# A change to a kernel

A Trainium2 kernel in raw Bass. Each change is traced through the code before it is run; then its result is given, and at the end why.

## The inputs

The reference program's inputs, by name, type and shape:

~~~text
x: float32 [128, 64, 256]
adj: float32 [64, 64]
L0_gnn_W1: float32 [512, 256]
L0_gnn_b1: float32 [512]
L0_gnn_g1: float32 [512]
L0_gnn_be1: float32 [512]
L0_gnn_W2: float32 [256, 512]
L0_gnn_b2: float32 [256]
L0_gnn_g2: float32 [256]
L0_gnn_be2: float32 [256]
L1_gnn_Wc: float32 [256, 256]
L1_gnn_bc: float32 [256]
L1_gnn_g1: float32 [256]
L1_gnn_be1: float32 [256]
L1_gnn_Wq: float32 [256, 256]
L1_gnn_Wk: float32 [256, 256]
L1_gnn_Wv: float32 [256, 256]
L1_gnn_Wo: float32 [256, 256]
L1_gnn_bo: float32 [256]
L1_gnn_g2: float32 [256]
L1_gnn_be2: float32 [256]
L1_gnn_W1: float32 [256, 512]
L1_gnn_b1: float32 [512]
L1_gnn_W2: float32 [512, 256]
L1_gnn_b2: float32 [256]
L1_gnn_g3: float32 [256]
L1_gnn_be3: float32 [256]
L2_gnn_Wg0: float32 [256, 256]
L2_gnn_bg0: float32 [256]
L2_gnn_Wg1: float32 [256, 256]
L2_gnn_bg1: float32 [256]
L2_gnn_Wih: float32 [4, 1024, 256]
L2_gnn_Whh: float32 [4, 1024, 256]
L2_gnn_bih: float32 [4, 1024]
L2_gnn_bhh: float32 [4, 1024]
L3_gnn_W: float32 [256, 256]
L3_gnn_a: float32 [512, 1]
~~~

## The kernel

This version passes the check below. Parts that the changes do not touch are left out, as marked.

~~~python
from contextlib import ExitStack
import concourse.bass as bass
from concourse import mybir
F32 = mybir.dt.float32
F16 = mybir.dt.float16
ALU = mybir.AluOpType
ACT = mybir.ActivationFunctionType
AX = mybir.AxisListType
P = 128
BATCH, NODES, DIM = 128, 64, 256
HID = 2 * DIM
HEADS = 4
# ... lines 13 to 15 left out
KT = DIM // P
HT = HID // P
TILE = 512
BLK = TILE // P
TILE_BATCHES = TILE // NODES
TILES = BATCH * NODES // TILE
STREAMS = 2
ROUNDS = TILES // STREAMS
BANKS = 4
EPS = 1e-5
WSCALE = 256.0
UNSCALE = 1.0 / WSCALE
# ... lines 28 to 34 left out
UNIT = 1024
def weight_places():
    at, place = 0, {}
# ... lines 38 to 44 left out
COLS = [("b1", HT), ("g1", HT), ("be1", HT), ("b2", KT), ("g2", KT), ("be2", KT), ("l1_b1", HT),
        ("bih", SKIPS * GATES // P), ("bhh", SKIPS * GATES // P), ("a", 2 * KT)]
ROWS = ["bc", "g1", "be1", "bo", "g2", "be2", "b2", "g3", "be3", "bg0", "bg1"]
def col_places():
    at, place = 0, {}
    for name, n in COLS:
        place[name] = (at, n)
# ... lines 52 to 57 stand in the diff
GATE_I, GATE_F, GATE_G, GATE_O = range(4)
NORMS = 7
LN_L0, LN_G1, LN_G2, LN_G3, LN_L1, LN_L2, LN_L3 = range(NORMS)
def cell_width(c):
    p = CELLS[c][0]
    return TILE // 2 if p == 1 else TILE_BATCHES * (NODES // p)
def cell_tokens(buf, c):
    p, step, first = CELLS[c]
    if first is not None:
        return buf[:, :, first:first + TILE // 2]
    windows = NODES // p
    return buf.rearrange("q k (b t) -> q k b t", t=NODES)[:, :, :, step:step + (windows - 1) * p + 1:p]
def like_cell(ap, c):
    p, _, first = CELLS[c]
    return ap if first is not None else ap.rearrange("q k (b w) -> q k b w", b=TILE_BATCHES)
def is_last_step(c):
    return CELLS[c][1] == CELLS[c][0] - 1
def build(nc, x, adj, adj_t, wpack, w3t, cols, rows, out):
    ctx = ExitStack()
    with ctx:
        def sb(name, shape, dt=F32):
            return ctx.enter_context(nc.sbuf_tensor(name, shape, dt))
        def sem(name):
            return ctx.enter_context(nc.semaphore(name))
# ... lines 82 to 101 left out
        xa = [sb(f"xa_{s}", [P, BLK, DIM]) for s in range(STREAMS)]
        t = [sb(f"t_{s}", [P, BLK, DIM]) for s in range(STREAMS)]
        x1 = [sb(f"x1_{s}", [P, BLK, DIM]) for s in range(STREAMS)]
        xb = [sb(f"xb_{s}", [P, BLK, DIM]) for s in range(STREAMS)]
        hl_a = [sb(f"hl_a_{s}", [P, 2, KT, TILE], F16) for s in range(STREAMS)]
        hl_b = [sb(f"hl_b_{s}", [P, 2, KT, TILE], F16) for s in range(STREAMS)]
        pool_mem = [sb(f"pool_mem_{s}", [P, 5 * KT * TILE]) for s in range(STREAMS)]
        stats = [sb(f"stats_{s}", [P, BLK, 6]) for s in range(STREAMS)]
        mv = [sb(f"mv_{s}", [P, BLK, 2]) for s in range(STREAMS)]
        ve = [sb(f"ve_{s}", [P, BLK]) for s in range(STREAMS)]
# ... lines 112 to 118 stand in the diff
        bnst1 = sb("bnst1", [P, HT, TILES, 6])
        bnst2 = sb("bnst2", [P, KT, TILES, 6])
        ps = [ctx.enter_context(nc.psum_tensor(f"ps_{s}", [P, BANKS, 512], F32)) for s in range(STREAMS)]
        h_dram = nc.dram_tensor("h_scratch", [TILES, P, HT, TILE], F32, kind="Internal").ap()
        o_dram = nc.dram_tensor("o_scratch", [TILES, P, KT, TILE], F32, kind="Internal").ap()
        x_tiles = x.rearrange("(r s b2 b) n d -> r s (b n) b2 d", r=ROUNDS, s=STREAMS, b=P // NODES)
        out_tiles = out.rearrange("(r s b2 b) n d -> r s (b n) b2 d", r=ROUNDS, s=STREAMS, b=P // NODES)
        h_tiles = h_dram.rearrange("(r s) p m n -> r s p m n", s=STREAMS)
        o_tiles = o_dram.rearrange("(r s) p m n -> r s p m n", s=STREAMS)
        def weight(name, k, c0, n):
            at, width = W_AT[name]
            a = at + k * width + c0
            return w_hi[:, a:a + n], w_lo[:, a:a + n]
# ... lines 132 to 138 left out
        def product(o, l, r, first, last):
            nc.tensor.matmul(o, l[0], r[0], start=first, stop=False, skip_group_check=True)
            nc.tensor.matmul(o, l[0], r[1], start=False, stop=False, skip_group_check=True)
            return nc.tensor.matmul(o, l[1], r[0], start=False, stop=last, skip_group_check=True)
        def zeros_like(ap):
            z = zero[:, 0:1]
            while len(z.shape) < len(ap.shape):
                z = z.unsqueeze(1)
            return z.broadcast_to(list(ap.shape))
# ... lines 148 to 152 left out
        with ExitStack() as pctx:
# ... lines 154 to 189 left out
            WA = ps[1][:, 0, 0:2 * KT]
# ... lines 191 to 333 left out
                def store(s, n):
                    sp.wait_ge(hid_out[s], n * HT + 1)
                    sp.dma_start(h_tiles[bass.ds(n - 1, 1), s].rearrange("o p m n -> (o p) m n"), hid[s])\
                        .then_inc(hid_stored[s], 16)
# ... lines 338 to 422 left out
                nc.vector.tensor_tensor(bn1[:, 0, :], vecs("g1"), small[:, 24:24 + HT], ALU.mult).then_inc(bn_step, 1)
# ... lines 424 to 432 left out
        with ExitStack() as pctx:
            def psems(name):
                return [pctx.enter_context(nc.semaphore(f"{name}_{s}")) for s in range(STREAMS)]
# ... lines 436 to 446 left out
                def store(s, n):
                    sp.wait_ge(o_out[s], n * KT + 1)
                    sp.dma_start(o_tiles[bass.ds(n - 1, 1), s].rearrange("o p m n -> (o p) m n"), act_in[s][:, :, :])\
                        .then_inc(o_stored[s], 16)
# ... lines 451 to 486 left out
                def high(s, n):
                    pool.wait_ge(o_ps[s], n)
                    for m in range(HT):
                        pool.wait_ge(rel[s], n * HT - (HT - 1 - m))
                        nc.gpsimd.tensor_tensor(hl[s][m // KT][:, 0, m % KT, :], hid[s][:, m, :],
                                                zero[:, 0:1].broadcast_to([P, TILE]), ALU.add).then_inc(rel_hi[s], 1)
# ... lines 493 to 499 left out
            def _(dve):
# ... lines 501 to 504 left out
                def low(s, n):
                    for m in range(HT):
                        dve.wait_ge(rel_hi[s], n * HT - (HT - 1 - m))
                        nc.vector.tensor_tensor(hl[s][m // KT][:, 1, m % KT, :], hid[s][:, m, :],
                                                hl[s][m // KT][:, 0, m % KT, :], ALU.subtract).then_inc(rel_lo[s], 1)
# ... lines 510 to 529 left out
                nc.vector.tensor_tensor(bn2[:, 0, :], vecs("g2"), small[:, 24:24 + KT], ALU.mult).then_inc(bn_step, 1)
                dve.wait_ge(bn_step, KT + 2)
                nc.vector.tensor_tensor(small[:, 32:32 + KT], m_v[:, :, 0], bn2[:, 0, :], ALU.mult).then_inc(bn_step, 1)
# ... lines 533 to 535 left out
            def _(pe):
                def second(s, n):
                    pe.wait_ge(o_out[s], n * KT - KT + 1)
                    for k in range(HT):
                        pe.wait_ge(rel_lo[s], n * HT - (HT - 1 - k))
                        half = hl[s][k // KT]
                        for m in range(KT):
                            mm = product(ps[s][:, m, :], weight("l0_w2", k, m * P, P),
                                         (half[:, 0, k % KT, :], half[:, 1, k % KT, :]), k == 0, k == HT - 1)
                    mm.then_inc(o_ps[s], 1)
# ... lines 546 to 548 left out
        with ExitStack() as pctx:
            def psems(name):
                return [pctx.enter_context(nc.semaphore(f"{name}_{s}")) for s in range(STREAMS)]
            x_in, o_in, out_stored, banks_free = (psems(n) for n in ("x_in", "o_in", "out_stored", "banks_free"))
            y_ok, y_ps = psems("y_ok"), psems("y_ps")
# ... lines 554 to 557 left out
            scaled_ok, shifted_ok, pre_ok, x1_ok, x2_ok = (
                psems(n) for n in ("scaled_ok", "shifted_ok", "pre_ok", "x1_ok", "x2_ok"))
            q_ps, k_ps, v_ps, q_ok, k_ok, v_ok = (psems(n) for n in ("q_ps", "k_ps", "v_ps", "q_ok", "k_ok", "v_ok"))
# ... lines 561 to 563 left out
            gate_ps, gate_ok, ig_ok, fc_ok, c_ok, tanh_ok, h_ok, h_hi, h_lo = (
                psems(n) for n in ("gate_ps", "gate_ok", "ig_ok", "fc_ok", "c_ok", "tanh_ok", "h_ok", "h_hi", "h_lo"))
            hf_ps, wh_ps, wh_ok, s_ps, s1_ok, e_ok, lrelu_ok, emask_ok, enmax_ok, eexp_ok, einv_ok, att_ps, att_t, av_ps = (
                psems(n) for n in ("hf_ps", "wh_ps", "wh_ok", "s_ps", "s1_ok", "e_ok", "lrelu_ok", "emask_ok", "enmax_ok",
                                   "eexp_ok", "einv_ok", "att_ps", "att_t", "av_ps"))
            XP, X1T, OT, X2T, XBT, H0, H1, XCT = range(8)
            FEATS = 8
# ... lines 571 to 576 stand in the diff
                return n * each - (each - 1 - j)
            GATE_LIST = [[GATE_I, GATE_G, GATE_O] if CELLS[c][1] == 0 else [GATE_I, GATE_G, GATE_F, GATE_O]
                         for c in range(NCELL)]
            GATE_AT = [sum(len(g) for g in GATE_LIST[:c]) for c in range(NCELL)]
            NGATE = sum(len(g) for g in GATE_LIST)
            STEPPED = [c for c in range(NCELL) if CELLS[c][1] > 0]
# ... lines 583 to 596 left out
            gates = [m[:, 0:2048].rearrange("p (g n) -> p g n", g=4) for m in mem]
            cell_c = [m[:, 2048:2560] for m in mem]
            cell_t = [m[:, 2560:3072] for m in mem]
            cell_h = [m[:, 3072:3584] for m in mem]
            cell_hl = [m[:, 3584:4096].bitcast(F16).rearrange("p (c n) -> p c n", c=2) for m in mem]
            state = [m[:, 4096:5120].rearrange("p (k n) -> p k n", k=KT) for m in mem]
            state_hl = feat_dst[H1]
# ... lines 604 to 608 left out
            xc = x1
            block = pctx.enter_context(nc.Block())
            @block.sync
            def _(sp):
                def load_o(s, r):
                    sp.dma_start(act_in[s][:, :, :], o_tiles[bass.ds(r, 1), s].rearrange("o p m n -> (o p) m n"))\
                        .then_inc(o_in[s], 16)
                def load_x(s, r):
                    sp.dma_start(xa[s][:, :, :], x_tiles[bass.ds(r, 1), s].rearrange("o p b d -> (o p) b d"))\
                        .then_inc(x_in[s], 16)
                def store(s, n):
# ... lines 620 to 637 stand in the diff
                    sp.wait_ge(out_stored[s], 16 * ROUNDS + 1)
            @block.tensor
            def _(pe):
                def turn_y(s, n):
                    pe.wait_ge(banks_free[s], n)
                    pe.wait_ge(y_ok[s], n * KT)
                    for f in range(KT):
                        for b in range(BLK):
                            mm = nc.tensor.transpose(by_token(s, 0)[:, b, f * P:(f + 1) * P],
                                                     act_in[s][:, f, b * P:(b + 1) * P], ident[:, :])
                    mm.then_inc(y_ps[s], 1)
                def chebyshev(s, n):
                    pe.wait_ge(ln_out[s], at(n, NORMS, LN_L0))
                    for f in range(KT):
                        for b in range(BLK):
                            mm = nc.tensor.matmul(by_feature(s, feat_bank[XP])[:, f, b * P:(b + 1) * P],
                                                  xa[s][:, b, f * P:(f + 1) * P], cheb_t[:, :], start=True, stop=True)
                    mm.then_inc(feat_ps[s], 1)
                def dense(s, src, name, bank):
                    kts = src.shape[2]
                    for b in range(BLK):
                        for k in range(kts):
                            mm = product(by_token(s, bank)[:, b, :],
# ... lines 661 to 663 left out
                def conv(s, n):
                    pe.wait_ge(feat_lo[s], at(n, FEATS, XP))
                    dense(s, hl_a[s][:, :, :, :], "wc", 0).then_inc(hc_ps[s], 1)
                def turn(s, src, j):
                    for f in range(KT):
                        for b in range(BLK):
                            mm = nc.tensor.transpose(by_feature(s, feat_bank[j])[:, f, b * P:(b + 1) * P],
                                                     src[s][:, b, f * P:(f + 1) * P], ident[:, :])
                    mm.then_inc(feat_ps[s], 1)
# ... lines 673 to 689 stand in the diff
                        if b == 2:
                            pe.wait_ge(v_ok[s], n)
                        for h in range(HEADS):
                            d = slice(h % 2 * HEAD_DIM, h % 2 * HEAD_DIM + HEAD_DIM)
                            mm = nc.tensor.matmul(score(s, b, h), q[s][d, h // 2, b * P:(b + 1) * P],
                                                  kk[s][d, h // 2, b * P:(b + 1) * P], start=True, stop=True)
                            if b % 2 == 1 and h >= HEADS - 2:
                                mm.then_inc(score_ps[s], 1)
                def turn_probs(s, n):
                    for b in range(BLK):
# ... lines 700 to 702 left out
                        for h in range(HEADS):
                            mm = nc.tensor.transpose(ps[s][:, SCORE_BANK[b], h * P:(h + 1) * P], prob[s][:, b, h, :],
                                                     ident[:, :])
                        mm.then_inc(prob_ps[s], 1)
                def attend(s, n):
                    pe.wait_ge(prob_t[s], n * BLK)
                    for b in range(BLK):
                        for h in range(HEADS):
                            d = slice(h % 2 * HEAD_DIM, h % 2 * HEAD_DIM + HEAD_DIM)
                            mm = nc.tensor.matmul(ps[s][d, feat_bank[OT] + h // 2, b * P:(b + 1) * P],
                                                  vv[s][:, b, h * HEAD_DIM:(h + 1) * HEAD_DIM], prob_tr[s][:, b, h, :],
                                                  start=True, stop=True)
                    mm.then_inc(feat_ps[s], 1)
                def attn_out(s, n):
                    pe.wait_ge(feat_lo[s], at(n, FEATS, OT))
                    dense(s, hl_a[s][:, :, :, :], "wo", 2).then_inc(wo_ps[s], 1)
# ... lines 719 to 721 left out
                def mlp_up(s, n):
                    pe.wait_ge(feat_lo[s], at(n, FEATS, X2T))
# ... lines 724 to 735 left out
                def gcn_dense(s, n, j):
                    pe.wait_ge(feat_lo[s], at(n, FEATS, (XBT, H0)[j]))
                    dense(s, (hl_a, hl_b)[j][s][:, :, :, :], ("wg0", "wg1")[j], 2).then_inc(wg_ps[s], 1)
# ... lines 739 to 745 left out
                def cell(s, n, c):
# ... lines 747 to 764 left out
                    if step > 0:
                        pe.wait_ge(h_lo[s], at(n, NCELL, c - 1))
                        for j, g in enumerate(GATE_LIST[c]):
# ... lines 768 to 773 left out
                            mm.then_inc(gate_ps[s], 1)
                def turn_state(s, n):
                    pe.wait_ge(h_ok[s], n * NCELL)
                    pe.wait_ge(gate_ok[s], n * NGATE)
                    for f in range(KT):
                        for b in range(BLK):
                            mm = nc.tensor.transpose(by_token(s, 0)[:, b, f * P:(f + 1) * P],
                                                     state[s][:, f, b * P:(b + 1) * P], ident[:, :])
                    mm.then_inc(hf_ps[s], 1)
                def turn_xc(s, n):
                    pe.wait_ge(ln_out[s], at(n, NORMS, LN_L2))
                    turn(s, xc, XCT)
                def gat_dense(s, n):
                    pe.wait_ge(feat_lo[s], at(n, FEATS, XCT))
                    src = hl_b[s]
# ... lines 789 to 791 left out
                    for b in range(BLK):
                        for k in range(KT):
                            mm = product(ps[s][:, 3, b:b + 1],
                                         (src[:, 0, k, b * P:(b + 1) * P], src[:, 1, k, b * P:(b + 1) * P]),
                                         (wa1[:, 0, k:k + 1], wa1[:, 1, k:k + 1]), k == 0, k == KT - 1)
                    mm.then_inc(s_ps[s], 1)
                    dense(s, src[:, :, :, :], "w3", 0).then_inc(wh_ps[s], 1)
                def turn_att(s, n):
                    pe.wait_ge(eexp_ok[s], n)
                    for b in range(BLK):
                        mm = nc.tensor.transpose(ps[s][:, 2, b * P:(b + 1) * P], att[s][:, b, :], ident[:, :])
                    mm.then_inc(att_ps[s], 1)
                def gat_mix(s, n):
                    pe.wait_ge(wh_ok[s], n)
                    pe.wait_ge(att_t[s], n)
                    for b in range(BLK):
# ... lines 808 to 829 stand in the diff
                    act.wait_ge(o_in[s], n * 16)
                    for m in range(KT):
                        nc.scalar.activation(act_in[s][:, m, :], act_in[s][:, m, :], ACT.Identity,
                                             bias=bn2[:, 1, m:m + 1], scale=bn2[:, 0, m:m + 1]).then_inc(y_ok[s], 1)
                def ln_apply(s, n, j, dst):
                    act.wait_ge(ln_nmr[s], at(n, NORMS, j))
                    for b in range(BLK):
                        op = nc.scalar.activation(dst[s][:, b, :], t[s][:, b, :], ACT.Identity, bias=nmr[s][:, b:b + 1],
                                                  scale=rstd[s][:, b:b + 1])
                    op.then_inc(ln_out[s], 1)
                def high(s, n, j):
# ... lines 841 to 850 stand in the diff
                    for b in range(BLK):
                        act.wait_ge(nmax_ok[s], at(n, BLK, b))
                        for h in range(HEADS):
# ... lines 854 to 857 left out
                def take_probs(s, n):
                    for b in range(BLK):
                        act.wait_ge(prob_ps[s], at(n, BLK, b))
                        nc.scalar.copy(prob_tr[s][:, b, :, :], ps[s][:, SCORE_BANK[b], :]
                                       .rearrange("p (h n) -> p h n", h=HEADS)).then_inc(prob_t[s], 1)
                def gelus(s, n):
                    for m in range(HT):
                        act.wait_ge(w1_ps[s], at(n, HT, m))
                        nc.scalar.activation(gelu[s][:, m, :], ps[s][:, HID_BANK[m], :], ACT.Gelu, bias=vec("l1_b1", m),
                                             scale=UNSCALE).then_inc(gelu_ok[s], 1)
                def cell(s, n, c):
                    p = CELLS[c][0]
# ... lines 870 to 875 stand in the diff
                            bias = ((p - 1) * 4 + g) * KT + m
                            op = nc.scalar.activation(gates[s][:, g, m * w:(m + 1) * w], ps[s][:, g, m * w:(m + 1) * w],
                                                      ACT.Tanh if g == GATE_G else ACT.Sigmoid,
                                                      bias=lstm_b[:, bias:bias + 1], scale=UNSCALE)
                        op.then_inc(gate_ok[s], 1)
                    act.wait_ge(c_ok[s], at(n, NCELL, c))
                    nc.scalar.activation(cell_t[s][:, 0:KT * w], cell_c[s][:, 0:KT * w], ACT.Tanh).then_inc(tanh_ok[s], 1)
                def take_wh(s, n):
                    act.wait_ge(wh_ps[s], n)
                    nc.scalar.activation(wh[s], by_token(s, 0), ACT.Copy, scale=UNSCALE).then_inc(wh_ok[s], 1)
                def gat_exps(s, n):
                    act.wait_ge(enmax_ok[s], n)
                    for b in range(BLK):
                        op = nc.scalar.activation(att[s][:, b, :], att[s][:, b, :], ACT.Exp, bias=smax[s][:, b:b + 1],
                                                  accum_out=ssum[s][:, b:b + 1])
                    op.then_inc(eexp_ok[s], 1)
# ... lines 892 to 926 stand in the diff
                    pool.wait_ge(ln_ve[s], at(n, NORMS, j))
                    nc.gpsimd.tensor_tensor(rstd[s][:, :], ve[s][:, :], nhalf[:, 0:BLK], ALU.pow).then_inc(ln_rstd[s], 1)
                def scale(s, n, j, name):
                    pool.wait_ge(ln_out[s], at(n, NORMS, j))
                    nc.gpsimd.tensor_tensor(t[s][:, :, :], t[s][:, :, :], row_of(name), ALU.mult).then_inc(scaled_ok[s], 1)
                def x1_bias(s, n):
                    pool.wait_ge(x1_ok[s], n)
                    pool.wait_ge(out_stored[s], n * 16 - 15)
                    nc.gpsimd.tensor_tensor(xb[s][:, :, :], x1[s][:, :, :], row_of("bo"), ALU.add).then_inc(pre_ok[s], 1)
                def probs(s, n):
                    for b in range(BLK):
                        pool.wait_ge(inv_ok[s], at(n, BLK, b))
                        nc.gpsimd.tensor_tensor(prob[s][:, b, :, :], prob[s][:, b, :, :],
                                                ssum[s][:, b * HEADS:(b + 1) * HEADS].unsqueeze(2)
                                                .broadcast_to([P, HEADS, P]), ALU.mult).then_inc(prob_ok[s], 1)
                def x2_bias(s, n):
                    pool.wait_ge(x2_ok[s], n)
                    nc.gpsimd.tensor_tensor(xb[s][:, :, :], x1[s][:, :, :], row_of("b2"), ALU.add).then_inc(pre_ok[s], 1)
                def gelu_high(s, n):
                    for m in range(HT):
                        pool.wait_ge(gelu_ok[s], at(n, HT, m))
                        nc.gpsimd.tensor_tensor(gelu_hl[s][:, 0, m, :], gelu[s][:, m, :],
                                                zero[:, 0:1].broadcast_to([P, TILE]), ALU.add)\
                            .then_inc(gelu_hi[s], 1)
                def xa_bias(s, n):
# ... lines 952 to 987 stand in the diff
                    nc.vector.memset(small[:, 42 + s:43 + s], 0.0).then_inc(banks_free[s], 1)
                    nc.vector.memset(small[:, 44 + s:45 + s], 0.0).then_inc(out_stored[s], 1)
                held = [0]
                def wait_apart(semaphore, value):
                    dve.wait_ge(semaphore, value)
                    nc.vector.memset(hold[:, held[0]:held[0] + 1], 0.0)
                    held[0] += 1
                def ln(s, n, j):
# ... lines 996 to 1004 left out
                    nc.vector.tensor_scalar(ve[s][:, :], mv[s][:, :, 1], EPS, None, ALU.add).then_inc(ln_ve[s], 1)
                def ln_shift(s, n, j):
                    dve.wait_ge(ln_rstd[s], at(n, NORMS, j))
                    nc.vector.scalar_tensor_tensor(nmr[s][:, :], mv[s][:, :, 0], -1.0, rstd[s][:, :], ALU.mult, ALU.mult)\
                        .then_inc(ln_nmr[s], 1)
                def add_y(s, n):
                    dve.wait_ge(x_in[s], n * 16)
                    dve.wait_ge(y_ps[s], n)
                    nc.vector.tensor_tensor(t[s][:, :, :], by_token(s, 0), xa[s][:, :, :], ALU.add).then_inc(t_ok[s], 1)
                    ln(s, n, LN_L0)
                def low(s, n, j):
# ... lines 1016 to 1018 left out
                    if j in feat_relu:
                        nc.vector.scalar_tensor_tensor(lo, src, 0.0, hi, ALU.max, ALU.subtract).then_inc(feat_lo[s], 1)
                    else:
                        nc.vector.tensor_tensor(lo, src, hi, ALU.subtract).then_inc(feat_lo[s], 1)
                def conv_bias(s, n):
                    dve.wait_ge(hc_ps[s], n)
                    nc.vector.scalar_tensor_tensor(t[s][:, :, :], by_token(s, 0), UNSCALE, row_of("bc"), ALU.mult, ALU.add)\
                        .then_inc(t_ok[s], 1)
                    ln(s, n, LN_G1)
# ... lines 1028 to 1033 left out
                def take_v(s, n):
                    dve.wait_ge(v_ps[s], n)
                    nc.vector.tensor_scalar(vv[s], by_token(s, 0), UNSCALE, None, ALU.mult).then_inc(v_ok[s], 1)
# ... lines 1037 to 1049 left out
                def invert_sums(s, n):
                    for b in range(BLK):
                        dve.wait_ge(exp_ok[s], at(n, BLK, b))
                        part = ssum[s][:, b * HEADS:(b + 1) * HEADS]
                        nc.vector.reciprocal(part, part).then_inc(inv_ok[s], 1)
# ... lines 1055 to 1060 left out
                def make_x2(s, n):
                    dve.wait_ge(scaled_ok[s], at(n, 3, 1))
                    nc.vector.tensor_tensor(x1[s][:, :, :], t[s][:, :, :], row_of("be2"), ALU.add).then_inc(x2_ok[s], 1)
                def gelu_low(s, n):
                    for m in range(HT):
                        dve.wait_ge(gelu_hi[s], at(n, HT, m))
                        nc.vector.tensor_tensor(gelu_hl[s][:, 1, m, :], gelu[s][:, m, :], gelu_hl[s][:, 0, m, :],
                                                ALU.subtract).then_inc(gelu_lo[s], 1)
                def add_mlp(s, n):
                    dve.wait_ge(pre_ok[s], at(n, 3, 1))
# ... lines 1071 to 1074 left out
                def add_xa(s, n):
                    dve.wait_ge(pre_ok[s], at(n, 3, 2))
                    dve.wait_ge(scaled_ok[s], at(n, 3, 2))
                    nc.vector.tensor_tensor(t[s][:, :, :], t[s][:, :, :], xb[s][:, :, :], ALU.add).then_inc(t_ok[s], 1)
                    ln(s, n, LN_L1)
                def gcn_bias(s, n, j):
                    dve.wait_ge(wg_ps[s], at(n, 2, j))
                    nc.vector.scalar_tensor_tensor(wg[s], by_token(s, 2), UNSCALE, row_of(("bg0", "bg1")[j]), ALU.mult,
                                                   ALU.add).then_inc(wg_ok[s], 1)
                def cell(s, n, c):
# ... lines 1085 to 1087 left out
                    if CELLS[c][1] == 0:
                        dve.wait_ge(gate_ok[s], gate_at(n, c, 1))
                        nc.vector.tensor_tensor(cc, g[GATE_I], g[GATE_G], ALU.mult).then_inc(c_ok[s], 1)
                    else:
                        i = STEPPED.index(c)
                        dve.wait_ge(gate_ok[s], gate_at(n, c, 1))
                        nc.vector.tensor_tensor(g[GATE_I], g[GATE_I], g[GATE_G], ALU.mult).then_inc(ig_ok[s], 1)
                        dve.wait_ge(gate_ok[s], gate_at(n, c, 2))
                        nc.vector.tensor_tensor(cc, cc, g[GATE_F], ALU.mult).then_inc(fc_ok[s], 1)
                        dve.wait_ge(fc_ok[s], at(n, len(STEPPED), i))
                        nc.vector.tensor_tensor(cc, cc, g[GATE_I], ALU.add).then_inc(c_ok[s], 1)
                    dve.wait_ge(tanh_ok[s], at(n, NCELL, c))
                    if is_last_step(c):
                        h, hi, lo = (cell_tokens(x, c) for x in
                                     (state[s], state_hl[s][:, 0, :, :], state_hl[s][:, 1, :, :]))
                        o, th = (like_cell(x.rearrange("q (k w) -> q k w", k=KT), c) for x in (g[GATE_O], tc))
                    else:
# ... lines 1105 to 1110 stand in the diff
                    dve.wait_ge(hf_ps[s], n)
                    nc.vector.tensor_tensor(t[s][:, :, :], by_token(s, 0), xb[s][:, :, :], ALU.add).then_inc(t_ok[s], 1)
                    ln(s, n, LN_L2)
                def gat_logits(s, n):
                    dve.wait_ge(s_ps[s], n)
                    nc.vector.tensor_scalar(s1[s], ps[s][:, 3, 0:BLK], UNSCALE, None, ALU.mult).then_inc(s1_ok[s], 1)
# ... lines 1117 to 1132 left out
                def gat_sums(s, n):
                    dve.wait_ge(eexp_ok[s], n)
                    nc.vector.reciprocal(ssum[s][:, 0:BLK], ssum[s][:, 0:BLK]).then_inc(einv_ok[s], 1)
                def add_gat(s, n):
                    dve.wait_ge(einv_ok[s], n)
                    dve.wait_ge(av_ps[s], n)
                    for b in range(BLK):
                        op = nc.vector.scalar_tensor_tensor(t[s][:, b, :], by_token(s, 0)[:, b, :], ssum[s][:, b:b + 1],
                                                            xc[s][:, b, :], ALU.mult, ALU.add)
                    op.then_inc(t_ok[s], 1)
                    ln(s, n, LN_L3)
# ... lines 1144 to 1187 stand in the diff
    from concourse.bass_utils import run_bass_kernel_spmd
    given = {k: np.asarray(v) for k, v in inputs.items()}
    def turned(a):
        return np.swapaxes(a, -1, -2)
    mats = {"l0_w1": turned(given["L0_gnn_W1"]), "l0_w2": turned(given["L0_gnn_W2"]), "wc": given["L1_gnn_Wc"],
            "wq": given["L1_gnn_Wq"], "wk": given["L1_gnn_Wk"], "wv": given["L1_gnn_Wv"], "wo": given["L1_gnn_Wo"],
            "w1": given["L1_gnn_W1"], "w2": given["L1_gnn_W2"], "wg0": given["L2_gnn_Wg0"], "wg1": given["L2_gnn_Wg1"],
# ... lines 1195 to 1216 left out
    args = [nc.dram_tensor(k, v.shape, mybir.dt.from_np(v.dtype), kind="ExternalInput").ap() for k, v in arrays.items()]
# ... lines 1218 to 1221 left out
~~~

## The check

Each version is built for the chip and then run in the instruction-level simulator with its race detector on. The run must end, and the outputs must be finite and agree with the reference within bounds. A version can fail by a data race, a semaphore race, a deadlock, NaN or inf, wrong values, a read of memory that it has not written, or a refusal by the build. The simulator fills memory that was never written with NaN and refuses most reads of bytes that still belong to an earlier tile. The race detector takes semaphore waits and drains, with what follows from them, as order. Queue order serves between TensorE's matmuls and transposes, except in the row-tile case below; on another engine it does not order a compute instruction's write after an earlier compute instruction's read, whatever the distance. It also counts as data races, when nothing orders them, two engines on one PSUM bank and 32-partition quadrant, reads included; two matmuls from different row tiles of one tiling mode into one bank and quadrant; and two Pool instructions in which different Q7 cores both read or both write the same 16 partitions, the cores being counted from each operand's start partition. A wait on an engine's compute instruction covers its earlier compute instructions. Most reads of SBUF or PSUM bytes last written under another tensor's name are refused, padding included.

## Change 1, to the kernel above

~~~diff
--- before.py
+++ after.py
@@ -52,6 +52,29 @@
         at += n
     return place, at
 C_AT, C_COLS = col_places()
+PARTS = 4
+SECOND, FIRST = "second", "first"
+SCHEDULE = [
+    (SECOND, "turn_xb"), (FIRST, "turn_y"), (SECOND, "gcn0"), (SECOND, "mix0"), (FIRST, "cheb"), (SECOND, "gcn1"),
+    (SECOND, "mix1"), (FIRST, "conv"), (SECOND, "cell0"), (SECOND, "cell1"), (FIRST, "turn_x1"), (SECOND, "cell2"),
+    (FIRST, "q"), (SECOND, "cell3"), (FIRST, "k"), (FIRST, "v"), (SECOND, "cell4"), (FIRST, "scores"), (SECOND, "cell5"),
+    (FIRST, "turn_probs"), (SECOND, "cell6"), (FIRST, "attend"), (SECOND, "cell7"), (FIRST, "attn_out"),
+    (SECOND, "cell8"), (FIRST, "turn_x2"), (SECOND, "cell9"), (FIRST, "mlp_up"), (SECOND, "cell10"),
+    (FIRST, "mlp_down"), (SECOND, "turn_state"), (SECOND, "turn_xc"), (SECOND, "gat"), (SECOND, "turn_att"),
+    (SECOND, "gat_mix")]
+def beside(second, first):
+    given = {SECOND: second, FIRST: first}
+    return [(name, *given[half]) for half, name in SCHEDULE if given[half] is not None]
+def opening():
+    return beside(None, (0, 1))
+def rounds(n):
+    return beside((0, n), (1, n)) + beside((1, n), (0, n + 1))
+def parts(n):
+    steps = rounds(n)
+    part = -(-len(steps) // PARTS)
+    return [steps[i:i + part] for i in range(0, len(steps), part)]
+def closing():
+    return beside((0, ROUNDS), (1, ROUNDS)) + beside((1, ROUNDS), None)
 CELLS = [(1, 0, 0), (1, 0, TILE // 2)]
 CELLS += [(p, step, None) for p in range(2, SKIPS + 1) for step in range(p)]
 NCELL = len(CELLS)
@@ -112,7 +135,7 @@
         rstd = [sb(f"rstd_{s}", [P, BLK]) for s in range(STREAMS)]
         nmr = [sb(f"nmr_{s}", [P, BLK]) for s in range(STREAMS)]
         zero = sb("zero", [P, 1])
-        hold = sb("hold", [P, 32])
+        hold = sb("hold", [P, 128])
         nhalf = sb("nhalf", [P, 2 * BLK])
         smax = [sb(f"smax_{s}", [P, BLK * HEADS]) for s in range(STREAMS)]
         ssum = [sb(f"ssum_{s}", [P, BLK * HEADS]) for s in range(STREAMS)]
@@ -571,6 +594,8 @@
             feat_dst = [hl_a, hl_b, hl_a, hl_b, hl_a, hl_b, hl_a, hl_b]
             feat_bank = [2, 2, 0, 0, 0, 0, 0, 2]
             feat_relu = [H0, H1]
+            FEAT_OF = {"cheb": XP, "turn_x1": X1T, "attend": OT, "turn_x2": X2T, "turn_xb": XBT, "mix0": H0, "mix1": H1,
+                       "turn_xc": XCT}
             SCORE_BANK = [2, 3, 0, 1]
             HID_BANK = [2, 3, 0, 1]
             def at(n, each, j):
@@ -620,18 +645,18 @@
                     sp.wait_ge(ln_out[s], at(n, NORMS, LN_L3))
                     sp.dma_start(out_tiles[bass.ds(n - 1, 1), s].rearrange("o p b d -> (o p) b d"), xb[s][:, :, :])\
                         .then_inc(out_stored[s], 16)
+                def load_next(s, n):
+                    sp.wait_ge(y_ps[s], n)
+                    load_o(s, n)
+                    sp.wait_ge(pre_ok[s], n * 3)
+                    load_x(s, n)
                 for s in range(STREAMS):
                     load_o(s, 0)
                     load_x(s, 0)
-                with sp.Fori(1, ROUNDS) as r:
-                    for s in range(STREAMS):
-                        sp.wait_ge(y_ps[s], r)
-                        load_o(s, r)
-                    for s in range(STREAMS):
-                        sp.wait_ge(pre_ok[s], r * 3)
-                        load_x(s, r)
-                    for s in range(STREAMS):
-                        store(s, r)
+                with sp.Fori(1, ROUNDS) as n:
+                    for s in range(STREAMS):
+                        load_next(s, n)
+                        store(s, n)
                 for s in range(STREAMS):
                     store(s, ROUNDS)
                 for s in range(STREAMS):
@@ -673,17 +698,21 @@
                 def turn_x1(s, n):
                     pe.wait_ge(x1_ok[s], n)
                     turn(s, x1, X1T)
-                def qkv(s, n):
+                def query(s, n):
                     pe.wait_ge(feat_lo[s], at(n, FEATS, X1T))
+                    rows_of(s, "wq", 0).then_inc(q_ps[s], 1)
+                def key(s, n):
+                    rows_of(s, "wk", 2).then_inc(k_ps[s], 1)
+                def value(s, n):
+                    pe.wait_ge(q_ok[s], n)
+                    dense(s, hl_b[s][:, :, :, :], "wv", 0).then_inc(v_ps[s], 1)
+                def rows_of(s, name, bank):
                     src = hl_b[s]
-                    for name, bank, done in (("wq", 0, q_ps), ("wk", 2, k_ps)):
-                        for m in range(KT):
-                            for k in range(KT):
-                                mm = product(ps[s][:, bank + m, :], weight(name, k, m * P, P),
-                                             (src[:, 0, k, :], src[:, 1, k, :]), k == 0, k == KT - 1)
-                        mm.then_inc(done[s], 1)
-                    pe.wait_ge(q_ok[s], n)
-                    dense(s, src[:, :, :, :], "wv", 0).then_inc(v_ps[s], 1)
+                    for m in range(KT):
+                        for k in range(KT):
+                            mm = product(ps[s][:, bank + m, :], weight(name, k, m * P, P),
+                                         (src[:, 0, k, :], src[:, 1, k, :]), k == 0, k == KT - 1)
+                    return mm
                 def scores(s, n):
                     pe.wait_ge(k_ok[s], n)
                     for b in range(BLK):
@@ -808,22 +837,27 @@
                         mm = nc.tensor.matmul(by_token(s, 0)[:, b, :], att_tr[s][:, b, :], wh[s][:, b, :],
                                               start=True, stop=True)
                     mm.then_inc(av_ps[s], 1)
-                with pe.Fori(1, ROUNDS + 1) as n:
-                    for stage in (turn_y, chebyshev, conv, turn_x1, qkv, scores, turn_probs, attend, attn_out, turn_x2,
-                                  mlp_up, mlp_down, turn_xb):
-                        for s in range(STREAMS):
-                            stage(s, n)
-                    for j in range(2):
-                        for s in range(STREAMS):
-                            gcn_dense(s, n, j)
-                        for s in range(STREAMS):
-                            gcn_mix(s, n, j)
-                    for c in range(NCELL):
-                        for s in range(STREAMS):
-                            cell(s, n, c)
-                    for stage in (turn_state, turn_xc, gat_dense, turn_att, gat_mix):
-                        for s in range(STREAMS):
-                            stage(s, n)
+                steps = {"turn_y": turn_y, "cheb": chebyshev, "conv": conv, "turn_x1": turn_x1, "q": query, "k": key,
+                         "v": value, "scores": scores, "turn_probs": turn_probs, "attend": attend, "attn_out": attn_out,
+                         "turn_x2": turn_x2, "mlp_up": mlp_up, "mlp_down": mlp_down, "turn_xb": turn_xb,
+                         "turn_state": turn_state, "turn_xc": turn_xc, "gat": gat_dense, "turn_att": turn_att,
+                         "gat_mix": gat_mix}
+                def run(name, s, n):
+                    if name.startswith("cell"):
+                        cell(s, n, int(name[4:]))
+                    elif name[:3] in ("gcn", "mix"):
+                        (gcn_dense if name[:3] == "gcn" else gcn_mix)(s, n, int(name[3:]))
+                    else:
+                        steps[name](s, n)
+                for name, s, n in opening():
+                    run(name, s, n)
+                with pe.Fori(1, ROUNDS) as r:
+                    for part in parts(r):
+                        with pe.Fori(0, 1):
+                            for name, s, n in part:
+                                run(name, s, n)
+                for name, s, n in closing():
+                    run(name, s, n)
             @block.scalar
             def _(act):
                 def norm_y(s, n):
@@ -841,10 +875,11 @@
                     act.wait_ge(feat_ps[s], at(n, FEATS, j))
                     nc.scalar.activation(feat_dst[j][s][:, 0, :, :], by_feature(s, feat_bank[j]),
                                          ACT.Relu if j in feat_relu else ACT.Copy).then_inc(feat_hi[s], 1)
-                def take_qk(s, n):
+                def take_q(s, n):
                     act.wait_ge(q_ps[s], n)
                     nc.scalar.activation(q[s], by_feature(s, 0), ACT.Copy, scale=UNSCALE * HEAD_DIM ** -0.5)\
                         .then_inc(q_ok[s], 1)
+                def take_k(s, n):
                     act.wait_ge(k_ps[s], n)
                     nc.scalar.activation(kk[s], by_feature(s, 2), ACT.Copy, scale=UNSCALE).then_inc(k_ok[s], 1)
                 def exps(s, n):
@@ -870,6 +905,7 @@
                     w = cell_width(c)
                     if c == 1:
                         act.wait_ge(h_ok[s], at(n, NCELL, 0))
+                        act.wait_ge(h_hi[s], at(n, NCELL, 0))
                     for j, g in enumerate(GATE_LIST[c]):
                         act.wait_ge(gate_ps[s], gate_at(n, c, j))
                         for m in range(KT):
@@ -892,35 +928,49 @@
                 def take_att(s, n):
                     act.wait_ge(att_ps[s], n)
                     nc.scalar.copy(att_tr[s], ps[s][:, 2, :].rearrange("p (b n) -> p b n", b=BLK)).then_inc(att_t[s], 1)
-                with act.Fori(1, ROUNDS + 1) as n:
-                    def each(stage, *args):
-                        for s in range(STREAMS):
-                            stage(s, n, *args)
-                    each(norm_y)
-                    each(ln_apply, LN_L0, xa)
-                    each(high, XP)
-                    each(ln_apply, LN_G1, t)
-                    each(high, X1T)
-                    each(take_qk)
-                    each(exps)
-                    each(take_probs)
-                    each(high, OT)
-                    each(ln_apply, LN_G2, t)
-                    each(high, X2T)
-                    each(gelus)
-                    each(ln_apply, LN_G3, t)
-                    each(ln_apply, LN_L1, xb)
-                    each(high, XBT)
-                    each(high, H0)
-                    each(high, H1)
-                    for c in range(NCELL):
-                        each(cell, c)
-                    each(ln_apply, LN_L2, xc)
-                    each(high, XCT)
-                    each(take_wh)
-                    each(gat_exps)
-                    each(take_att)
-                    each(ln_apply, LN_L3, xb)
+                def run(name, s, n):
+                    if name == "turn_y":
+                        norm_y(s, n)
+                        ln_apply(s, n, LN_L0, xa)
+                    elif name == "conv":
+                        ln_apply(s, n, LN_G1, t)
+                    elif name == "q":
+                        take_q(s, n)
+                    elif name == "k":
+                        take_k(s, n)
+                    elif name == "scores":
+                        exps(s, n)
+                    elif name == "turn_probs":
+                        take_probs(s, n)
+                    elif name == "attn_out":
+                        ln_apply(s, n, LN_G2, t)
+                    elif name == "mlp_up":
+                        gelus(s, n)
+                    elif name == "mlp_down":
+                        ln_apply(s, n, LN_G3, t)
+                        ln_apply(s, n, LN_L1, xb)
+                    elif name.startswith("cell"):
+                        cell(s, n, int(name[4:]))
+                    elif name == "turn_state":
+                        ln_apply(s, n, LN_L2, xc)
+                    elif name == "gat":
+                        take_wh(s, n)
+                        gat_exps(s, n)
+                    elif name == "turn_att":
+                        take_att(s, n)
+                    elif name == "gat_mix":
+                        ln_apply(s, n, LN_L3, xb)
+                    elif name in FEAT_OF:
+                        high(s, n, FEAT_OF[name])
+                for name, s, n in opening():
+                    run(name, s, n)
+                with act.Fori(1, ROUNDS) as r:
+                    for part in parts(r):
+                        with act.Fori(0, 1):
+                            for name, s, n in part:
+                                run(name, s, n)
+                for name, s, n in closing():
+                    run(name, s, n)
             @block.gpsimd
             def _(pool):
                 def ln_root(s, n, j):
@@ -952,36 +1002,48 @@
                     pool.wait_ge(t_ok[s], at(n, NORMS, LN_G3))
                     nc.gpsimd.tensor_tensor(xb[s][:, :, :], xa[s][:, :, :], row_of("be3"), ALU.add).then_inc(pre_ok[s], 1)
                 def cell(s, n, c):
-                    pool.wait_ge(h_ok[s], at(n, NCELL, c))
                     w = cell_width(c)
+                    o, th, hi = gates[s][:, GATE_O, 0:KT * w], cell_t[s][:, 0:KT * w], cell_hl[s][:, 0, 0:KT * w]
                     if is_last_step(c):
-                        h = cell_tokens(state[s], c)
-                        nc.gpsimd.tensor_tensor(cell_tokens(state_hl[s][:, 0, :, :], c), h, zeros_like(h), ALU.add)\
-                            .then_inc(h_hi[s], 1)
-                    else:
-                        h = cell_h[s][:, 0:KT * w]
-                        nc.gpsimd.tensor_tensor(cell_hl[s][:, 0, 0:KT * w], h, zeros_like(h), ALU.add).then_inc(h_hi[s], 1)
-                with pool.Fori(1, ROUNDS + 1) as n:
-                    def each(stage, *args):
-                        for s in range(STREAMS):
-                            stage(s, n, *args)
-                    each(ln_root, LN_L0)
-                    each(ln_root, LN_G1)
-                    each(scale, LN_G1, "g1")
-                    each(x1_bias)
-                    each(probs)
-                    each(ln_root, LN_G2)
-                    each(scale, LN_G2, "g2")
-                    each(x2_bias)
-                    each(gelu_high)
-                    each(xa_bias)
-                    each(ln_root, LN_G3)
-                    each(scale, LN_G3, "g3")
-                    each(ln_root, LN_L1)
-                    for c in range(NCELL):
-                        each(cell, c)
-                    each(ln_root, LN_L2)
-                    each(ln_root, LN_L3)
+                        o, th = (like_cell(x.rearrange("q (k w) -> q k w", k=KT), c) for x in (o, th))
+                        hi = cell_tokens(state_hl[s][:, 0, :, :], c)
+                    pool.wait_ge(tanh_ok[s], at(n, NCELL, c))
+                    nc.gpsimd.tensor_tensor(hi, o, th, ALU.mult).then_inc(h_hi[s], 1)
+                def run(name, s, n):
+                    if name == "turn_y":
+                        ln_root(s, n, LN_L0)
+                    elif name == "conv":
+                        ln_root(s, n, LN_G1)
+                        scale(s, n, LN_G1, "g1")
+                        x1_bias(s, n)
+                    elif name == "scores":
+                        probs(s, n)
+                    elif name == "attn_out":
+                        ln_root(s, n, LN_G2)
+                        scale(s, n, LN_G2, "g2")
+                        x2_bias(s, n)
+                    elif name == "mlp_up":
+                        gelu_high(s, n)
+                    elif name == "mlp_down":
+                        ln_root(s, n, LN_G3)
+                        xa_bias(s, n)
+                        scale(s, n, LN_G3, "g3")
+                        ln_root(s, n, LN_L1)
+                    elif name.startswith("cell"):
+                        cell(s, n, int(name[4:]))
+                    elif name == "turn_state":
+                        ln_root(s, n, LN_L2)
+                    elif name == "gat_mix":
+                        ln_root(s, n, LN_L3)
+                for name, s, n in opening():
+                    run(name, s, n)
+                with pool.Fori(1, ROUNDS) as r:
+                    for part in parts(r):
+                        with pool.Fori(0, 1):
+                            for name, s, n in part:
+                                run(name, s, n)
+                for name, s, n in closing():
+                    run(name, s, n)
             @block.vector
             def _(dve):
                 for s in range(STREAMS):
@@ -1105,6 +1167,7 @@
                         h, hi, lo = cell_h[s][:, 0:KT * w], cell_hl[s][:, 0, 0:KT * w], cell_hl[s][:, 1, 0:KT * w]
                         o, th = g[GATE_O], tc
                     nc.vector.tensor_tensor(h, o, th, ALU.mult).then_inc(h_ok[s], 1)
+                    dve.wait_ge(h_ok[s], at(n, NCELL, c))
                     dve.wait_ge(h_hi[s], at(n, NCELL, c))
                     nc.vector.tensor_tensor(lo, h, hi, ALU.subtract).then_inc(h_lo[s], 1)
                 def add_state(s, n):
@@ -1144,44 +1207,54 @@
                 def end_tile(s, n):
                     ln_shift(s, n, LN_L3)
                     nc.vector.memset(small[:, 42 + s:43 + s], 0.0).then_inc(banks_free[s], 1)
-                with dve.Fori(1, ROUNDS + 1) as n:
-                    def each(stage, *args):
-                        for s in range(STREAMS):
-                            stage(s, n, *args)
-                    each(add_y)
-                    each(ln_shift, LN_L0)
-                    each(low, XP)
-                    each(conv_bias)
-                    each(ln_shift, LN_G1)
-                    each(make_x1)
-                    each(low, X1T)
-                    each(take_v)
-                    each(mask_scores)
-                    each(invert_sums)
-                    each(low, OT)
-                    each(add_attn)
-                    each(ln_shift, LN_G2)
-                    each(make_x2)
-                    each(low, X2T)
-                    each(gelu_low)
-                    each(add_mlp)
-                    each(ln_shift, LN_G3)
-                    each(add_xa)
-                    each(ln_shift, LN_L1)
-                    each(low, XBT)
-                    each(gcn_bias, 0)
-                    each(low, H0)
-                    each(gcn_bias, 1)
-                    each(low, H1)
-                    for c in range(NCELL):
-                        each(cell, c)
-                    each(add_state)
-                    each(ln_shift, LN_L2)
-                    each(low, XCT)
-                    each(gat_logits)
-                    each(gat_sums)
-                    each(add_gat)
-                    each(end_tile)
+                def run(name, s, n):
+                    if name == "turn_y":
+                        add_y(s, n)
+                        ln_shift(s, n, LN_L0)
+                    elif name == "conv":
+                        conv_bias(s, n)
+                        ln_shift(s, n, LN_G1)
+                        make_x1(s, n)
+                    elif name == "v":
+                        take_v(s, n)
+                    elif name == "scores":
+                        mask_scores(s, n)
+                        invert_sums(s, n)
+                    elif name == "attn_out":
+                        add_attn(s, n)
+                        ln_shift(s, n, LN_G2)
+                        make_x2(s, n)
+                    elif name == "mlp_up":
+                        gelu_low(s, n)
+                    elif name == "mlp_down":
+                        add_mlp(s, n)
+                        ln_shift(s, n, LN_G3)
+                        add_xa(s, n)
+                        ln_shift(s, n, LN_L1)
+                    elif name.startswith("gcn"):
+                        gcn_bias(s, n, int(name[3:]))
+                    elif name.startswith("cell"):
+                        cell(s, n, int(name[4:]))
+                    elif name == "turn_state":
+                        add_state(s, n)
+                        ln_shift(s, n, LN_L2)
+                    elif name == "gat":
+                        gat_logits(s, n)
+                        gat_sums(s, n)
+                    elif name == "gat_mix":
+                        add_gat(s, n)
+                        end_tile(s, n)
+                    elif name in FEAT_OF:
+                        low(s, n, FEAT_OF[name])
+                for name, s, n in opening():
+                    run(name, s, n)
+                with dve.Fori(1, ROUNDS) as r:
+                    for part in parts(r):
+                        with dve.Fori(0, 1):
+                            for name, s, n in part:
+                                run(name, s, n)
+                for name, s, n in closing():
+                    run(name, s, n)
 def kernel(**inputs):
     import numpy as np
     import concourse.bacc as bacc
~~~

### Trace

1. Inventory, in diff order.
- Module level: `SCHEDULE`, `beside`, `opening`, `rounds`, `parts`, `closing`.
- `hold` grows from 32 to 128 columns.
- `FEAT_OF` maps step names to feature indices.
- SP: `load_next(s, n)` then `store(s, n)` per stream. Semaphores `y_ps`, `pre_ok`, `ln_out`, `o_in`, `x_in`, `out_stored`; buffers `act_in`, `xa`, `xb`.
- PE: `qkv` is split into `query`, `key`, `value` (banks 0-1, 2-3, 0-1). The driver becomes opening, `Fori(1, ROUNDS)` with inner `Fori(0, 1)`, closing.
- ACT: `take_qk` is split; cell 1 also waits on `h_hi`; new driver.
- Pool: `cell` waits on `tanh_ok` and multiplies `gates` O by `cell_t` straight into the fp16 high half. `xa_bias` moves behind `ln_root(LN_G3)`; new driver.
- DVE: a wait on `h_ok` before `lo`; new driver.

2. Does each stream run every round once? TILES = 16, ROUNDS = 8. Opening runs FIRST(0,1). Trip r=1 runs SECOND(0,1) beside FIRST(1,1), then SECOND(1,1) beside FIRST(0,2). Trip 4 runs SECOND(0,4), FIRST(1,4), SECOND(1,4), FIRST(0,5). The last trip, 7, ends with FIRST(0,8). Closing runs SECOND(0,8), FIRST(1,8), SECOND(1,8). FIRST has 14 steps and SECOND 21, so `rounds` gives 70; `part` = 18 gives lists of 18, 18, 18, 16. Nothing is dropped.

3. Do the counters still match? Feature order inside a stream is cheb, turn_x1, attend, turn_x2, turn_xb, mix0, mix1, turn_xc: indices 0 to 7. Norms run L0 (turn_y), G1 (conv), G2 (attn_out), G3 and L1 (mlp_down), L2 (turn_state), L3 (gat_mix): 0 to 6. For n=2, `at(2, 7, LN_L0)` = 8, the first increment after round 1's seven. `pre_ok` is still x1_bias, x2_bias, xa_bias. All counters are per stream.

4. Can an engine wait for a later step of the schedule?
- turn_y: ACT norm_y, PE transpose, DVE add_y, Pool root, DVE shift, ACT apply; all inside one step.
- conv: ACT apply G1, Pool scale, DVE make_x1, Pool x1_bias; closed inside the step.
- scores: PE needs `k_ok` and `v_ok` from the earlier k and v steps. turn_probs consumes the Pool probabilities of scores.
- mlp_down: Pool root G3, then `xa_bias` waiting on `t_ok` at G3. That increment precedes `ln_ve`, and both fall in this step, so the swap adds no wait for a later step. `scale` follows ACT's G3, then root L1.
- cell1 on ACT needs `h_hi` of cell0, an earlier step.
Visible edges point to the same or an earlier step, so no cycle is found.

5. Can SP starve a stream? The order for n is load(0), store(0), load(1), store(1). Round 2 of stream 0 needs load index 1, which waits for `y_ps[0]` >= 1 and `pre_ok[0]` >= 3, both from FIRST(0,1). store(0,1) waits for L3 of SECOND(0,1); load(1,1) comes next and is first used by FIRST(1,2), beside SECOND(0,2). x1_bias(0,2) wants `out_stored` >= 17, namely the initial 1 plus store(0,1), whose source is complete before FIRST(0,2). Trip 7 loads index 7; two final stores follow. SP does not block the schedule.

6. Is `xa`, `act_in` or `xb` overwritten early? `load_x` follows `pre_ok` = 3n; `xa_bias` is the last printed reader and itself follows `t_ok` G3. `load_o` follows the transpose counted by `y_ps`. Pool's next write to `xb` waits for the store DMA's full count of 16. The Trainium skill says only the full increment means the DMA landed, and 17 is a full one above the initial 1.

7. Are streams sharing memory now that they are in different halves? `ps_0` and `ps_1` are four banks each, and `pool_mem`, `hl_a`, `hl_b` are per stream. Within a stream, FIRST(n+1) follows SECOND(n) on every engine. For PSUM, turn_y(n+1) waits `banks_free` = n+1, incremented after DVE add_gat, which waited `av_ps`. For `t`, add_y(n+1) waits `y_ps`, PE waited `y_ok`, and ACT's norm_y is behind its L3 apply. Both reuses are ordered by waits.

8. Pool's new read: is O ready? ACT writes O as the last gate of either `GATE_LIST` form, then tanh. The wait on `tanh_ok` covers ACT's earlier sigmoid. Shapes: cell 2 has w = 8*32 = 256, KT*w = 512 in every view. Cell 6 (p=3, last) has w = 8*21 = 168; `like_cell` gives [128,2,8,21] and `cell_tokens` gives 21 windows at stride 3. For p=1 both are [128,2,256]. All operands are SBUF, legal for Pool.

9. Is Pool's output slot free? It follows `tanh_ok(c)`, hence ACT's waits on `gate_ps(c)`, so PE has read the previous high half. It also follows `c_ok(c)`, and DVE's `lo(c-1)` is earlier on DVE. Cell 0 writes tokens 0:256 of `hl_a` while cell 1 uses 256:512; low(H1) on DVE is ahead of `c_ok(0)`. Ordered.

10. Can ACT overwrite O or `cell_t` while Pool still reads? Cell 1: `act.wait_ge(h_hi[s], at(n, NCELL, 0))`, value 1 in round 1. Steps above 0: ACT waits `gate_ps`, PE waited `h_lo(c-1)`, DVE waited `h_hi(c-1)`. Cells 2, 4 and 7 start a skip layer; their PE wait is in lines 747 to 764, left out, though their input includes state tokens just written, for example token 3 at cell 4 from cell 3. After cell 10, DVE's lo waited `h_hi`, then add_state, `ln_nmr` and ACT's L2 apply follow, ahead of `wh` and `att` writes.

11. DVE's `lo` reads `h` and `hi`. Pool no longer waits for `h_ok`, so the old transitive order is gone. The added `dve.wait_ge(h_ok[s], at(n, NCELL, c))` supplies it. The Trainium skill warns that DRAIN does not make a same-engine read-after-write safe; the semaphore does. The next `cell_h` write is behind `tanh_ok(c+1)`, which is behind PE's wait on `h_lo(c)`. Values: `hi` is fp16 of the same fp32 product, so `h - hi` stays the residual.

12. `hold`: each step is now traced four times rather than twice, so at most 64 of 128 columns. Growth is 384 bytes per partition. The query/key/value split keeps the feature wait ahead of q and the `q_ok` wait ahead of banks 0-1.

13. Weighing: no failure appears in printed lines. The riskiest new access is Pool's read of O and `cell_t` beside ACT's next writes, closed by `h_hi` at cell 1 and by the `h_lo` chain elsewhere; the left-out PE waits at layer starts leave a small doubt. The forecast is a pass.

Verdict before the run: it passes the check (chance of passing: 83 in 100).

### Result

The version passed the check.

## Why change 1 passed

A near version failed with a data race:

~~~text
RaceCondition: Single-core race (core 0)
WRITE(pool_mem_0) without proper synchronization with prior op READ(pool_mem_0) which is Pool instruction #103, but this WRITE is only synchronized with Pool instructions through #101.
Prior Instruction I-7452 :  PL TensorTensor wait:S[tanh_ok_0]>=R[Pool_tmp_7449] out=[dt.float16@hl_a_0_set:[[2048, 128], [512, 2], [1, 256]]] in=[dt.float32@pool_mem_0_set+1536:[[5120, 128], [1, 512]], dt.float32@pool_mem_0_set+2560:[[5120, 128], [1, 512]]] op=AluOpType.mult  update:S[h_hi_0]++1
[cut]
~~~

From that version to this one:

~~~diff
--- before.py
+++ after.py
@@ -906,4 +906,5 @@
                     if c == 1:
                         act.wait_ge(h_ok[s], at(n, NCELL, 0))
+                        act.wait_ge(h_hi[s], at(n, NCELL, 0))
                     for j, g in enumerate(GATE_LIST[c]):
                         act.wait_ge(gate_ps[s], gate_at(n, c, j))
~~~

The riskiest place is the start of cell 1. Pool's `cell` now runs `nc.gpsimd.tensor_tensor(hi, o, th, ALU.mult)`, so it reads `gates` O and `cell_t`, which ACT rewrites for the next cell. Cell 1 has step 0, so the printed `if step > 0:` block, with its wait on `h_lo`, is skipped. ACT's `h_ok` wait covers only DVE's multiply. In the kernel before the change that sufficed, because Pool read `h` and not those two buffers. Now `act.wait_ge(h_hi[s], at(n, NCELL, 0))` covers Pool's read; in round 1 its value is 11 - 10 = 1.

The near version lacks exactly that line. Its message names the unprotected read: Pool instruction #103 reads `pool_mem_0_set+1536`, which is gate 3 (O) at 3 * 512, and `+2560`, which is `cell_t`. Its output in `hl_a_0_set`, 2 by 256 from offset 0, marks cell 0 of stream 0. The message cuts the writer off; it is likely ACT's write of cell 1's gate O.

The deciding rule is the check's: semaphore waits give order, and different engines have none without them. For later steps of a layer the order runs through `h_hi`, DVE's `lo`, `h_lo`, PE and `gate_ps`. The run passed in the simulator; a chip run of this version is not run.

The trace in hindsight. The forecast was right. Step 10 decided it: it named cell 1 as the place where ACT could overwrite O under Pool's read, and gave the `h_hi` wait with the right value, 1. Step 11 correctly covered the order that DVE lost when Pool stopped waiting on `h_ok`. Step 10 left open the PE waits at the starts of cells 2, 4 and 7, which stand in left-out lines; the race-free run settles that doubt for the simulator, without showing which line does it. The run also bears out step 4's finding of no cycle and agrees with step 12 that 128 columns of `hold` are enough; it does not show the count of 64.

To carry over. When a computation is repeated on another engine to shorten a chain, list the buffers that engine newly reads and check that their next writer waits for it, above all at steps where the usual chain of waits is skipped, as at cell 1 here.
